# A change to a kernel

A Trainium2 kernel in Tile. Each change is traced through the code before it is run; then its result is given, and at the end why.

## The inputs

The reference program's inputs, by name, type and shape:

~~~text
x: float32 [16, 128, 512]
ctx_512: float32 [16, 128, 128]
L0_ffn_gate_weight: float32 [32, 512]
L0_ffn_e_bias: float32 [32]
L0_ffn_w1: float32 [32, 256, 512]
L0_ffn_w2: float32 [32, 512, 256]
L0_ffn_w3: float32 [32, 256, 512]
L0_ffn_shared_w1: float32 [256, 512]
L0_ffn_shared_w2: float32 [512, 256]
L0_ffn_shared_w3: float32 [256, 512]
~~~

## The kernel

This version passes the check below. Parts that the changes do not touch are left out, as marked.

~~~python
from contextlib import ExitStack, nullcontext
import concourse.bass as bass
import concourse.tile as tile
from concourse import mybir
from concourse.bass import ts
from concourse.masks import make_identity
from concourse._compat import with_exitstack
F32 = mybir.dt.float32
F16 = mybir.dt.float16
I32 = mybir.dt.int32
AF = mybir.ActivationFunctionType
ALU = mybir.AluOpType
AX = mybir.AxisListType
PSUM = bass.MemoryType.PSUM
DRAM = bass.MemoryType.DRAM
P = 128
EPS = 1e-5
HD = 16
G = 4
NG = 8
TOPK_GROUP = 4
SCALING = 2.5
LOWEST = -3.4e38
TOPK = 8
NW = 3
ROOM = [704, 660, 640, 628, 616, 608, 604, 600, 596, 584, 580, 560, 544, 540, 540, 536]
ROOM += [528, 520, 512, 512, 508, 500, 496, 492, 488, 480, 480, 472, 464, 460, 448, 440]
CAPS = (
    [704, 672] + [640] * 3 + [608] * 6 + [576] + [544] * 6 + [512] * 7 + [480] * 5 + [448] * 2
)
ORDER = [18, 0, 11, 1, 29, 2, 3, 4]
ORDER += [r for k in range(6) for r in (5 + k, 12 + k)]
ORDER += [*range(19, 29), 30, 31]
BIG = 32768
WARM = 18
FILL = {-1: 4, 0: 3}
# ... lines 37 to 52 left out
):
    nc = tc.nc
    B, S, D = x.shape
    E, _, ND, I = w1.shape
    NI = I // P
    KV = D // HD // G
    NT = B
    NTB = NT // 4
    TB = 512
    GE = E // NG
    begins = [sum(CAPS[r] for r in ORDER[:k]) for k in range(E + 1)]
    begin_of = {r: begins[k] for k, r in enumerate(ORDER)}
    NS = begins[E] // P
    const = ctx.enter_context(tc.tile_pool(name="const", bufs=1))
    xpool = ctx.enter_context(tc.tile_pool(name="xp", bufs=1))
    xnp = ctx.enter_context(tc.tile_pool(name="xnp", bufs=3))
    dram = ctx.enter_context(tc.tile_pool(name="dram", bufs=1, space=DRAM))
    ident = const.tile([P, P], F32, name="ident")
    xs = [xpool.tile([P, D], F32, tag=f"x{b}", name=f"x{b}") for b in range(B)]
    xnT = [
        xpool.tile([P, ND, TB], F32, tag=f"xnT{k}", name=f"xnT{k}") for k in range(NTB)
    ]
    def layernorm_stats(b, mv):
        st = xnp.tile([P, 6], F32, tag="st", name="st")
        nc.vector.bn_stats(st, xs[b])
        nc.vector.bn_aggr(mv[:, b, :], st)
    def layernorm_rstd(mv, rstd, eng):
        n = mv.shape[1]
        ve = xnp.tile([P, B], F32, tag="ve", name="ve")[:, 0:n]
        eng.tensor_scalar(ve, mv[:, :, 1], EPS, None, ALU.add)
        r = xnp.tile([P, B], I32, tag="r", name="r")[:, 0:n]
# ... lines 84 to 87 left out
        h = xnp.tile([P, B], F32, tag="h", name="h")[:, 0:n]
# ... lines 89 to 99 left out
    def normalized_T(b, mv, rstd, dst, ps_tr):
        xn = xnp.tile([P, D], F32, tag="xn", name="xn")
        nc.vector.tensor_scalar(
            xn, xs[b], mv[:, b, 0:1], rstd[:, b : b + 1], ALU.subtract, ALU.mult
        )
        tr = ps_tr.tile([P, ND, P], F32, tag="tr", name="tr")
        for k in range(ND):
            nc.tensor.transpose(tr[:, k, :], xn[:, ts(k, P)], ident)
        nc.scalar.copy(dst, tr)
        return xn
    rc = ctx.enter_context(tc.tile_pool(name="rc", bufs=1))
    fp = ctx.enter_context(tc.tile_pool(name="fp", bufs=2))
    sap = ctx.enter_context(tc.tile_pool(name="sap", bufs=1))
    mv1 = const.tile([P, B, 2], F32, name="mv1")
    rstd1 = const.tile([P, B], F32, name="rstd1")
    mv2 = const.tile([P, B, 2], F32, name="mv2")
    rstd2 = const.tile([P, B], F32, name="rstd2")
    logits = const.tile([P, NT, E], F32, name="logits")
    gw = const.tile([P, ND, E], F32, name="gw")
    eb = const.tile([P, E], F32, name="eb")
    sup = const.tile([P, 2, ND, I], F32, name="sup")
    sdn = const.tile([P, NI, D], F32, name="sdn")
    rows = dram.tile([NT * P, D + E], F32, name="rows")
    not_small = const.tile([1, 1], I32, name="not_small")
    token = const.tile([P, NS], I32, name="token")
    owner = const.tile([P, E], F32, name="owner")
    owner2 = const.tile([P, E - 1], F32, name="owner2")
    order = const.tile([1, E], I32, name="order")
    limit = const.tile([P, E], F32, name="limit")
    more = const.tile([1, 1], I32, name="more")
    def first_rstd(first, n, eng=nc.vector):
        bs = slice(first, first + n)
        layernorm_rstd(mv1[:, bs, :], rstd1[:, bs], eng)
    def iota(shape, pattern, mult, dtype, name, base=0):
        i = ints.tile(shape, I32, tag="i", name="i")
        nc.gpsimd.iota(i, pattern, base=base, channel_multiplier=mult)
        f = rc.tile(shape, dtype, name=name)
        nc.gpsimd.tensor_copy(f, i)
        return f
    def fixed(shape, dtype, name, value):
        t = rc.tile(shape, dtype, name=name)
        nc.gpsimd.memset(t, value)
        return t
    SYNC = mybir.DependencyInfo(mybir.DependencyClass.Sync, mybir.DependencyReason.DATA)
    ORDERED = {
# ... lines 145 to 150 left out
    in_order.enter_context(tc.manual_schedule(engines=ORDERED))
    table = const.tile([P, 1], F32, name="table")
    nc.vector.memset(table, 0.0)
    wz = const.tile([P, P], F32, name="wz")
    nc.vector.memset(wz, 0.0)
    make_identity(nc, ident)
    ints = ctx.enter_context(tc.tile_pool(name="ints", bufs=2))
# ... lines 158 to 165 left out
    before = fixed([P, P], F16, "before", 0.0)
# ... lines 167 to 173 left out
    for i in range(1, NG):
        nc.gpsimd.memset(tri[:, i, 0:i], 1.0)
    def second_rstd(first, n, eng=nc.vector):
        bs = slice(first, first + n)
        layernorm_rstd(mv2[:, bs, :], rstd2[:, bs], eng)
    xn2 = {}
    def gate_rows(b, eng):
        xn = xnp.tile([P, D], F32, tag="xn", name="xn")
        eng.tensor_scalar(
            xn, xs[b], mv2[:, b, 0:1], rstd2[:, b : b + 1], ALU.subtract, ALU.mult
        )
        nc.sync.dma_start(rows[ts(b, P), 0:D], xn)
        xn2[b] = xn
    def gate_turn(b, pool, tag="tr", copy=nc.scalar.copy):
        xn = xn2.pop(b)
        tr = pool.tile([P, ND, P], F32, tag=tag, name="tr")
        for k in range(ND):
            nc.tensor.transpose(tr[:, k, :], xn[:, ts(k, P)], ident)
        copy(xnT[b // 4][:, :, ts(b % 4, P)], tr)
    def gate_logits(b, ps_lg):
        cols = ts(b % 4, P)
        lg = ps_lg.tile([P, 2 * P], F32, tag="lg", name="lg")[:, 0:E]
        for k in range(ND):
            nc.tensor.matmul(
                lg,
                lhsT=xnT[b // 4][:, k, cols],
                rhs=gw[:, k, :],
                start=(k == 0),
                stop=(k == ND - 1),
            )
        nc.vector.tensor_copy(logits[:, b, :], lg)
    acts = [sap.tile([P, NI, TB], F32, name=f"sa{k}") for k in range(NTB)]
    def shared_up(k, i, bank, later, products):
        g, u = bank(), bank()
        sl = fp.tile([P, TB], F32, tag="ssl", name="ssl")
        for w, acc in ((0, g), (1, u)):
            for d in range(ND):
                nc.tensor.matmul(
                    acc,
                    lhsT=sup[:, w, d, ts(i, P)],
                    rhs=xnT[k][:, d, :],
                    start=(d == 0),
                    stop=(d == ND - 1),
                )
                if d == ND - 1 and w == 0:
                    later.append(lambda: nc.scalar.activation(sl, g, AF.Silu))
                if d == ND - 1 and w == 1:
                    products.append(
                        lambda: nc.vector.tensor_tensor(acts[k][:, i, :], sl, u, ALU.mult)
                    )
                yield
    HP = 2 * HD
    NJ = KV // 2
    quarter = [slice(4 * k, 4 * k + 4) for k in range(NTB)]
    def attention_small():
        with ExitStack() as ph:
            kpool = ph.enter_context(tc.tile_pool(name="kp", bufs=1))
            ap2 = ph.enter_context(tc.tile_pool(name="ap2", bufs=2))
            pp = ph.enter_context(tc.tile_pool(name="pp", bufs=5))
            ps_sc = ph.enter_context(tc.tile_pool(name="ps_sc", bufs=2, space=PSUM))
            ps_tr = ph.enter_context(tc.tile_pool(name="ps_tr", bufs=1, space=PSUM))
            ps_lg = ph.enter_context(tc.tile_pool(name="ps_lg", bufs=1, space=PSUM))
            ps_oT = ph.enter_context(tc.tile_pool(name="ps_oT", bufs=1, space=PSUM))
            ps_o = ph.enter_context(tc.tile_pool(name="ps_o", bufs=1, space=PSUM))
            qTs, ps, oTs, xqs = {}, {}, {}, {}
            cn = kpool.tile([P, B, KV * HD], F32, name="cn")
            cTs = kpool.tile([P, B, P], F32, name="cTs")
            def load_keys(k, eng):
                eng.dma_start(
                    cTs[:, quarter[k], :], cT[quarter[k]].rearrange("b e t -> e b t")
                )
            def load_values(k, eng):
                eng.dma_start(
                    cn[:, quarter[k], :], c[quarter[k]].rearrange("b t e -> t b e")
                )
# ... lines 249 to 256 left out
            for k in range(1, NTB):
# ... lines 258 to 261 left out
                if k == 1:
                    nc.sync.dma_start(gw, gwT)
                    nc.sync.dma_start(eb, e_bias.to_broadcast([P, E]))
            nc.sync.dma_start(sup[:, 0], sw1)
            nc.sync.dma_start(sup[:, 1], sw3)
            nc.sync.dma_start(sdn, sw2)
            warm = ps_o.tile([P, P], F32, tag="o", name="warm")
            def keep_warm(n):
                for _ in range(n):
                    nc.tensor.matmul(warm, lhsT=wz, rhs=wz, start=True, stop=True)
            keep_warm(WARM)
            nc.scalar.activation(table, table, AF.Exp)
            odd = kpool.tile([P, 2], F32, name="odd")
# ... lines 275 to 281 left out
            kzs = [kpool.tile([P, 4, 2, P], F32, name=f"kz{k}") for k in range(2)]
            vas = [kpool.tile([P, 4, KV, HP], F32, name=f"va{k}") for k in range(2)]
            def keys(k):
                for i in range(2):
                    to, of = kzs[k % 2][:, :, i, :], cTs[:, quarter[k], :]
                    if k == 0:
                        nc.scalar.activation(to, of, AF.Copy, scale=odd[:, i : i + 1])
                    else:
                        nc.gpsimd.tensor_scalar(to, of, odd[:, i : i + 1], None, ALU.mult)
            def fixed_values(k, eng):
                eng.memset(vas[k], 0.0)
                eng.memset(vas[k][:, :, :, HD : HD + 1], 1.0)
            def values_of(k):
                (nc.gpsimd.tensor_copy if k else nc.scalar.copy)(
                    vas[k % 2][:, :, :, 0:HD].rearrange("p b k d -> p (b k) d"),
                    cn[:, quarter[k], :].rearrange("p b (k d) -> p (b k) d", d=HD),
                )
            kn = kpool.tile([P, NTB, 4 * KV], F32, name="kn")
            def key_lengths(k):
                sq = kpool.tile([P, 4 * KV, HD], F32, tag="sq", name="sq")
                nc.scalar.activation(
                    sq.rearrange("p k d -> p (k d)"),
                    cn[:, quarter[k], :].rearrange("p b e -> p (b e)"),
                    AF.Square,
                )
                nc.vector.tensor_reduce(kn[:, k, :], sq, AX.X, ALU.add)
            km = kpool.tile([P, 1], F32, name="km")
            kTs = []
            def longest():
                nc.vector.tensor_reduce(km, kn, AX.XY, ALU.max)
            def longest_turned():
                kTs.append(ps_lg.tile([P, 2 * P], F32, tag="lg", name="kT")[0:1, 0:P])
                nc.tensor.transpose(kTs[0], km, ident)
            def compare_lengths():
                kmax = kpool.tile([1, 1], F32, name="kmax")
                nc.vector.tensor_reduce(kmax, kTs[0], AX.X, ALU.max)
                nc.vector.tensor_scalar(
                    not_small, kmax, 75.0**2 * HD / D, None, ALU.is_ge
                )
            def rows_of(b):
                xqs[b] = ap2.tile([P, G, KV, HD], F32, tag="xq", name="xq")
                nc.vector.tensor_scalar(
                    xqs[b].rearrange("p g k d -> p k g d"),
                    xs[b].rearrange("p (k g d) -> p k g d", g=G, d=HD),
                    mv1[:, b, 0:1],
                    rstd1[:, b : b + 1],
                    ALU.subtract,
                    ALU.mult,
                )
# ... lines 331 to 337 left out
            def queries(b):
                xn = xqs.pop(b)
                tr = ps_tr.tile([P, G, P], F32, tag="tr", name="tr")
                for g in range(G):
                    nc.tensor.transpose(
                        tr[:, g, :], xn[:, g].rearrange("p k d -> p (k d)"), ident
                    )
                qT = ap2.tile([P, G, P], F32, tag="qT", name="qT")
                nc.vector.tensor_copy(qT, tr)
                qTs[b] = qT
            def scores(b, i):
                scs = [
                    ps_sc.tile([P, 2, G, P], F32, tag="sc", name="sc") for _ in range(NJ // 2)
                ]
                for j in range(NJ):
                    rows = slice(j * HP, (j + 1) * HP)
                    nc.tensor.matmul(
                        scs[j // 2][:, j % 2],
                        lhsT=kzs[b // 4 % 2][rows, b % 4, i, :],
                        rhs=qTs[b][rows],
                        start=True,
                        stop=True,
                        tile_position=(j * HP, 0),
                    )
                for j, sc in enumerate(scs):
                    p = pp.tile([P, 2, G, P], F32, tag="p", name="p")
                    nc.scalar.activation(p, sc, AF.Exp, scale=1.0 / HD**0.5)
                    ps[b, i, 2 * j], ps[b, i, 2 * j + 1] = p[:, 0], p[:, 1]
            def values(b, i):
                oT = ps_oT.tile([P, G, P], F32, tag="oT", name="oT")
                for j in range(NJ):
                    nc.tensor.matmul(
                        oT[j * HP : (j + 1) * HP],
                        lhsT=vas[b // 4 % 2][:, b % 4, 2 * j + i, :],
                        rhs=ps.pop((b, i, j)),
                        start=True,
                        stop=True,
                        tile_position=(0, j * HP),
                    )
                t = ap2.tile([P, G, P], F32, tag="oTs", name="oTs")
                nc.vector.tensor_copy(t, oT)
                oTs[b, i] = t
            def added(b, i):
                t = oTs.pop((b, i))
                o = ps_o.tile([P, G, NJ, HP], F32, tag="o", name="o")
                for g in range(G):
                    nc.tensor.transpose(
                        o[:, g].rearrange("p j e -> p (j e)"), t[:, g, :], ident
                    )
                ri = ap2.tile([P, G, NJ], F32, tag="ri", name="ri")
                nc.vector.reciprocal(ri, o[:, :, :, HD])
                at = ap2.tile([P, G, NJ, HD], F32, tag="at", name="at")
                nc.vector.tensor_tensor(
                    at,
                    o[:, :, :, 0:HD],
                    ri.unsqueeze(3).to_broadcast([P, G, NJ, HD]),
                    ALU.mult,
                )
                part = xs[b].rearrange("p (j i g d) -> p i g j d", i=2, g=G, d=HD)[:, i]
                nc.gpsimd.tensor_tensor(part, part, at, ALU.add)
            parts_of = {}
            fold = kpool.tile([P, E], F32, name="fold")
            def fold_of():
                nc.vector.tensor_reduce(
                    fold, ident.rearrange("p (k e) -> p e k", e=E), AX.X, ALU.add
                )
            def gate_parts(b):
                lgT = ps_lg.tile([P, 2 * P], F32, tag="lg", name="lgT")
                for k in range(ND):
                    nc.tensor.matmul(
                        lgT[k * E : (k + 1) * E],
                        lhsT=gw[:, k, :],
                        rhs=xnT[b // 4][:, k, ts(b % 4 // 2, 2 * P)],
                        start=True,
                        stop=True,
                        tile_position=(0, k * E),
                    )
                parts_of[b] = ap2.tile([P, 2 * P], F32, tag="lgTs", name="lgTs")
                nc.scalar.copy(parts_of[b], lgT)
            def gate_sums(b):
                t = parts_of.pop(b)
                lg = ps_lg.tile([P, 2 * P], F32, tag="lg", name="lg2")[:, 0 : 2 * E]
                for i in range(2):
                    nc.tensor.matmul(
                        lg[:, ts(i, E)], lhsT=t[:, ts(i, P)], rhs=fold, start=True, stop=True
                    )
                nc.vector.tensor_copy(
                    logits[:, b : b + 2, :], lg.rearrange("p (b e) -> p b e", e=E)
                )
            items = [(b, i) for b in range(B) for i in range(2)]
            N = len(items)
            head, tail = {}, {}
            def at_head(n, f, *a):
                head.setdefault(n, []).append((f, a))
            def at_tail(n, f, *a):
                tail.setdefault(n, []).append((f, a))
# ... lines 434 to 453 left out
            for k in range(NTB):
                at_head(17 + k, key_lengths, k)
            at_head(21, longest)
            at_tail(21, longest_turned)
            at_tail(22, compare_lengths)
            turned, parts, sums = {}, {}, {}
            at_head(4, fold_of)
            step = 0
            for first, n in ((0, 4), (4, 4), (8, 2), (10, 2)):
                for b in range(first, first + n):
                    at_tail(2 * b + 4, layernorm_stats, b, mv2)
                done = 2 * (first + n - 1) + 4
                at_head(done + 1, second_rstd, first, n, nc.gpsimd)
                for b in range(first, first + n):
                    step = max(step + 1, done + 3)
                    at_head(step, gate_rows, b, nc.gpsimd)
                    turned[step + (2 if b < 10 else 1)] = b
                    if b % 2 and b < 10:
                        parts[step + 3], sums[step + 4] = b - 1, b - 1
            at_tail(28, layernorm_stats, 12, mv2)
            at_head(30, layernorm_stats, 13, mv2)
            at_head(30, second_rstd, 12, 2, nc.gpsimd)
            at_tail(31, gate_rows, 12, nc.vector)
            queries(0)
            keep_warm(FILL[-1])
            for n in range(N):
                for f, a in head.get(n, ()):
                    f(*a)
                scores(*items[n])
                if n == 1:
                    queries(1)
                if n > 0:
                    values(*items[n - 1])
                if n in parts:
                    gate_parts(parts[n])
                if n % 2 == 0 and 0 < n // 2 < B - 1:
                    queries(n // 2 + 1)
                keep_warm(FILL.get(n, 0))
                if n in sums:
                    gate_sums(sums[n])
                if n > 1:
                    added(*items[n - 2])
                if n in turned:
                    gate_turn(turned[n], ps_tr)
                for f, a in tail.get(n, ()):
                    f(*a)
            gu = ps_sc.tile([P, 2, G, P], F32, tag="sc", name="gu")
            banks = iter([gu[:, i].rearrange("p g s -> p (g s)") for i in range(2)])
            later, products = [], []
            matmuls = shared_up(0, 0, lambda: next(banks), later, products)
            def filler(n):
                for _ in range(n):
                    next(matmuls)
            added(*items[N - 2])
            values(*items[N - 1])
            gate_rows(13, nc.vector)
            gate_turn(12, ps_tr)
            added(*items[N - 1])
            gate_turn(13, ps_tr)
            layernorm_stats(14, mv2)
            gate_parts(10)
            filler(1)
            gate_sums(10)
            nc.scalar.activation(table, table, AF.Sigmoid)
            layernorm_stats(15, mv2)
# ... lines 519 to 521 left out
            filler(2)
            gate_rows(15, nc.vector)
            gate_rows(14, nc.vector)
            gate_sums(12)
            gate_turn(15, ps_tr)
            gate_turn(14, ps_o, "o", nc.vector.tensor_copy)
            filler(1)
            gate_parts(14)
            gate_sums(14)
            filler(3)
            return later, products
    def attention_general():
        for b in range(B):
            nc.sync.dma_start(xs[b], x[b])
        with ExitStack() as ph:
            ps_tr = ph.enter_context(tc.tile_pool(name="ps_tr", bufs=1, space=PSUM))
            kpool = ph.enter_context(tc.tile_pool(name="kp", bufs=1))
            ap2 = ph.enter_context(tc.tile_pool(name="ap2", bufs=2))
            ap3 = ph.enter_context(tc.tile_pool(name="ap3", bufs=3))
            ps_sc = ph.enter_context(tc.tile_pool(name="ps_sc", bufs=3, space=PSUM))
            ps_pT = ph.enter_context(tc.tile_pool(name="ps_pT", bufs=2, space=PSUM))
            ps_o = ph.enter_context(tc.tile_pool(name="ps_o", bufs=2, space=PSUM))
            NKB = 2
            kbds = []
            for i in range(NKB):
                kb = kpool.tile([P, ND, 2 * G, P], F32, tag=f"kbd{i}", name=f"kbd{i}")
                (nc.gpsimd if i else nc.vector).memset(kb, 0.0)
                kbds.append(kb)
            def load_bd(b):
                src = cT[b].rearrange("(n k d) t -> d k n t", n=ND, k=2)
                for j in range(2 * G):
                    nc.sync.dma_start(
                        kbds[b % NKB][j * HD : (j + 1) * HD, :, j, :], src[:, j // G]
                    )
# ... lines 556 to 560 left out
            def prepare(b):
                if b > 0:
                    load_bd(b)
                cv = ap3.tile([P, KV * HD], F32, tag="cv", name="cv")
                nc.sync.dma_start(cv, c[b])
                va = ap3.tile([P, KV, HD + 1], F32, tag="va", name="va")
# ... lines 567 to 570 left out
                qT = ap2.tile([P, ND, P], F32, tag="qT", name="qT")
                normalized_T(b, mv1, rstd1, qT, ps_tr)
                qTs[b], vas[b] = qT, va
            def scores(b, k):
                sc = ps_sc.tile([P, G, P], F32, tag="sc", name="sc")
                nc.tensor.matmul(
                    sc,
                    lhsT=qTs[b][:, k // 2, :],
                    rhs=kbds[b % NKB][:, k // 2, (k % 2) * G : (k % 2 + 1) * G, :],
                    start=True,
                    stop=True,
                )
                mx = ap3.tile([P, G], F32, tag="mx", name="mx")
                nc.vector.tensor_reduce(mx, sc, AX.X, ALU.max)
                ex = ap3.tile([P, G, P], F32, tag="ex", name="ex")
                nc.vector.tensor_tensor(
                    ex, sc, mx.unsqueeze(2).to_broadcast([P, G, P]), ALU.subtract
                )
                nc.scalar.activation(ex, ex, AF.Exp, scale=1.0 / HD**0.5)
                scs[b, k] = ex
            def transposed(b, k):
                ex = scs.pop((b, k))
                pp = ps_pT.tile([P, G, P], F32, tag="pp", name="pp")
                for g in range(G):
                    nc.tensor.transpose(pp[:, g, :], ex[:, g, :], ident)
                pT = ap3.tile([P, G, P], F32, tag="pT", name="pT")
                nc.scalar.copy(pT, pp)
                pTs[b, k] = pT
            HK = KV // 2
            def values(b, k):
                pT = pTs.pop((b, k))
                if k % HK == 0:
                    os[b] = ps_o.tile([P, HK, G, HD + 1], F32, tag="o", name="o")
                o = os[b]
                for g in range(G):
                    nc.tensor.matmul(
                        o[:, k % HK, g, :],
                        lhsT=pT[:, g, :],
                        rhs=vas[b][:, k, :],
                        start=True,
                        stop=True,
                    )
                if k % HK == HK - 1:
                    of = o.rearrange("p k g e -> p (k g) e")
                    ri = ap2.tile([P, HK * G], F32, tag="ri", name="ri")
                    nc.vector.reciprocal(ri, of[:, :, HD])
                    at = ap2.tile([P, HK * G, HD], F32, tag="at", name="at")
                    nc.vector.tensor_tensor(
                        at,
                        of[:, :, 0:HD],
                        ri.unsqueeze(2).to_broadcast([P, HK * G, HD]),
                        ALU.mult,
                    )
                    half = xs[b][:, ts(k // HK, HK * G * HD)]
                    nc.gpsimd.tensor_tensor(
                        half, half, at.rearrange("p h d -> p (h d)"), ALU.add
                    )
# ... lines 628 to 639 left out
        with ExitStack() as ph:
            ps_lg = ph.enter_context(tc.tile_pool(name="ps_lg", bufs=1, space=PSUM))
            ps_tr = ph.enter_context(tc.tile_pool(name="ps_tr", bufs=1, space=PSUM))
            for b in range(B):
                layernorm_stats(b, mv2)
            second_rstd(0, B)
            for b in range(B):
                gate_rows(b, nc.vector)
                gate_turn(b, ps_tr)
                gate_logits(b, ps_lg)
    def all_weights(comb):
        with tc.tile_pool(name="rt", bufs=1) as rt:
            def new(shape, name):
                return rt.tile(shape, F32, tag=name, name=name)
# ... lines 654 to 659 left out
            NQ = NT * NG
# ... lines 661 to 717 left out
    def rest():
        with ExitStack() as ctx:
            keep = ctx.enter_context(tc.tile_pool(name="keep", bufs=1))
            wp = ctx.enter_context(tc.tile_pool(name="wp", bufs=2))
            comb = keep.tile([P, NT, E], F32, name="comb")
            nc.sync.dma_start(comb, rows.rearrange("(t p) d -> p t d", p=P)[:, :, D:])
            full = [P, NT, E]
            past = keep.tile(full, F32, name="past")
# ... lines 726 to 732 left out
            with tc.tile_pool(name="ps_tr", bufs=2, space=PSUM) as ps_tr:
                for b in range(B):
                    nc.sync.dma_start(xs[b], out[b])
                    xn2[b] = xnp.tile([P, D], F32, tag="xn", name="xn")
                    nc.sync.dma_start(xn2[b], rows[ts(b, P), 0:D])
                    gate_turn(b, ps_tr)
            def expert_sum(up, dn, e=None):
                for k in range(NTB):
                    a = wp.tile([P, NI, TB], F32, tag="a", name="a")
                    for i in range(NI):
                        gu = [ps_gu.tile([P, TB], F32, tag="gu", name="gu") for _ in range(2)]
                        for w in range(2):
                            for d in range(ND):
                                nc.tensor.matmul(
                                    gu[w],
                                    lhsT=up[:, w, d, ts(i, P)],
                                    rhs=xnT[k][:, d, :],
                                    start=(d == 0),
                                    stop=(d == ND - 1),
                                )
                        sl = wp.tile([P, TB], F32, tag="sl", name="sl")
                        nc.scalar.activation(sl, gu[0], AF.Silu)
                        nc.vector.tensor_tensor(a[:, i, :], sl, gu[1], ALU.mult)
                    for b in range(4 * k, 4 * k + 4):
                        y = ps_y.tile([P, D], F32, tag="y", name="y")
                        for i in range(NI):
                            nc.tensor.matmul(
                                y,
                                lhsT=a[:, i, ts(b % 4, P)],
                                rhs=dn[:, i, :],
                                start=(i == 0),
                                stop=(i == NI - 1),
                            )
                        if e is None:
                            nc.vector.tensor_tensor(xs[b], y, xs[b], ALU.add)
                        else:
                            nc.vector.scalar_tensor_tensor(
                                xs[b], y, comb[:, b, e : e + 1], xs[b], ALU.mult, ALU.add
                            )
# ... lines 772 to 777 left out
            with tc.If(flag > 0):
                attention_general()
                all_weights(comb)
                with ExitStack() as ph:
                    ps_gu = ph.enter_context(tc.tile_pool(name="ps_gu", bufs=4, space=PSUM))
                    ps_y = ph.enter_context(tc.tile_pool(name="ps_y", bufs=2, space=PSUM))
                    expert_sum(sup, sdn)
            with ExitStack() as ph:
                ps_gu = ph.enter_context(tc.tile_pool(name="ps_gu", bufs=4, space=PSUM))
                ps_y = ph.enter_context(tc.tile_pool(name="ps_y", bufs=2, space=PSUM))
                for e in range(E):
                    up = wp.tile([P, 2, ND, I], F32, tag="up", name="up")
                    dn = wp.tile([P, NI, D], F32, tag="dn", name="dn")
# ... lines 791 to 795 left out
    def slot_tokens(b, sr, sq, tile_q, tok, oh, engine, meanwhile=()):
        n = tile_q.shape[1]
        hr = oh.tile([P, TOPK, P], F16, tag="hr", name="hr")
        hq = oh.tile([P, TOPK, n], F16, tag="hq", name="hq")
# ... lines 800 to 806 left out
        ht = oh.tile([P, TOPK, P], F16, tag="ht", name="ht")
# ... lines 808 to 822 left out
    def finish_tokens(token, tok, oh):
        empty = oh.tile(list(tok.shape), F32, tag="empty", name="empty")
        nc.vector.tensor_scalar(empty, tok, 0.5, float(2 * NT * P), ALU.is_lt, ALU.mult)
        nc.vector.scalar_tensor_tensor(token, tok, -1.0, empty, ALU.add, ALU.add)
    def experts(ups, in_order, later, products):
# ... lines 828 to 830 left out
        wp = ctx.enter_context(tc.tile_pool(name="wp", bufs=1))
        wup = [wp.tile([P, 2, ND, I], F32, name=f"wup{r}") for r in range(NW)]
        wdn = [wp.tile([P, NI, D], F32, name=f"wdn{r}") for r in range(NW)]
        NG_BUF = 8
        xgs = [wp.tile([P, D + E], F32, name=f"xg{r}") for r in range(NG_BUF)]
        for t in xgs:
            nc.gpsimd.memset(t, 0.0)
        ranked = wp.tile([E, 2, E + 1], F32, name="ranked")
        rank_at = wp.tile([E, E], F32, name="rank_at")
# ... lines 840 to 845 left out
        in_next = wp.tile([P, E - 1], F32, name="in_next")
# ... lines 847 to 850 left out
        outside = wp.tile([P, E - 1], F32, name="outside")
# ... lines 852 to 854 left out
        token2 = wp.tile([P, E - 1], I32, name="token2")
        ps_y = ctx.enter_context(tc.tile_pool(name="ps_y", bufs=1, space=PSUM))
        ps_z = ctx.enter_context(tc.tile_pool(name="ps_z", bufs=1, space=PSUM))
        ps_gu = ctx.enter_context(tc.tile_pool(name="ps_gu", bufs=2, space=PSUM, side="right"))
        ps_rt = early.enter_context(tc.tile_pool(name="ps_rt", bufs=1, space=PSUM))
        ps_sm = early.enter_context(tc.tile_pool(name="ps_sm", bufs=2, space=PSUM))
        oh = early.enter_context(tc.tile_pool(name="oh", bufs=2))
        tok = ps_rt.tile([P, NS], F32, tag="tok", name="tok")
        last = []
# ... lines 864 to 879 left out
        def bank():
            return ps_gu.tile([P, TB], F32, tag="gu", name="gu")
        def all_ups():
            for k, i in ups:
                yield from shared_up(k, i, bank, later, products)
        matmuls = all_ups()
        def up_matmuls(n):
            for _ in range(n):
                next(matmuls, None)
        def route():
            rt = early.enter_context(tc.tile_pool(name="rt", bufs=1))
            def new(shape, name, dtype=F32, home=None):
                return rt.tile(shape, dtype, tag=home or name, name=name)
# ... lines 893 to 904 left out
            NQ = NT * NG
# ... lines 906 to 975 left out
            small = ps_sm.tile([P, 512], F32, tag="small", name="count")
# ... lines 977 to 1006 left out
            rank = ps_rt.tile([P, NT, E], F32, tag="rank", name="rank")
            nc.tensor.matmul(rank, lhsT=before, rhs=sel, start=True, stop=False)
            for b in range(NT - 1):
# ... lines 1010 to 1016 left out
                if b == 3:
                    small2 = ps_sm.tile([P, 512], F32, tag="small", name="places")
# ... lines 1019 to 1082 left out
            def flags():
                over = new([1, E], "over")
                nc.vector.tensor_copy(over, count[0:1])
                nc.vector.tensor_tensor(over, over, cap[0:1], ALU.subtract)
                most = new([1, 1], "most")
                nc.vector.tensor_reduce(most, over, AX.X, ALU.max)
                nc.vector.scalar_tensor_tensor(
                    more, most, float(ROOM[0]), not_small, ALU.is_gt, ALU.max
                )
                nc.vector.tensor_tensor(owner2, owner[:, 1:], owner[:, : E - 1], ALU.subtract)
                nc.vector.tensor_tensor(owner2, owner2, in_next, ALU.mult)
                nc.vector.tensor_tensor(owner2, owner2, owner[:, : E - 1], ALU.add)
            def weights():
                nc.vector.scalar_tensor_tensor(
                    comb,
                    comb,
                    SCALING,
                    sm.unsqueeze(2).to_broadcast([P, NT, E]),
                    ALU.mult,
                    ALU.mult,
                )
                nc.sync.dma_start(rows.rearrange("(t p) d -> p t d", p=P)[:, :, D:], comb)
            return sr, sq, weights, flags
        def shared_down(b):
            y = (ps_y, ps_z)[b % 2].tile([P, D], F32, tag="y", name="y")
            for i in range(NI):
                nc.tensor.matmul(
                    y,
                    lhsT=acts[b // 4][:, i, ts(b % 4, P)],
                    rhs=sdn[:, i, :],
                    start=(i == 0),
                    stop=(i == NI - 1),
                )
            products.append(lambda: add_down(b, y))
        def add_down(b, y):
            nc.vector.tensor_tensor(xs[b], y, xs[b], ALU.add)
            nc.sync.dma_start(out[b], xs[b])
        sr, sq, weights, flags = route()
        downs = iter(range(B))
        held = []
# ... lines 1123 to 1158 left out
        ps_x = ctx.enter_context(tc.tile_pool(name="ps_x", bufs=2, space=PSUM))
        tp = ctx.enter_context(tc.tile_pool(name="tp", bufs=3))
        pieces = []
        for k in range(E):
# ... lines 1163 to 1166 left out
            else:
                pieces.append((k, first, end))
        def parts(j):
            for n, (k, first, end) in enumerate(pieces):
                a, b = max(first, j * P), min(end, (j + 1) * P)
                if a < b:
                    yield n, a - j * P, b - j * P, a - first
        xg, yws = {}, {}
        wt = wp.tile([P, NS], F32, name="wt")
        def gather(j):
            t = xgs[j % NG_BUF]
            nc.gpsimd.indirect_dma_start(
                out=t,
                out_offset=None,
                in_=rows[:, :],
                in_offset=bass.IndirectOffsetOnAxis(ap=token[:, j : j + 1], axis=0),
                bounds_check=NT * P - 1,
                oob_is_err=False,
            )
            xg[j] = t
        H = P // 2
        NX = 4
        def turn(js):
            trs = [
                ps_x.tile([P, 2, 2, ND, H], F32, tag="trx", name="trx")
# ... lines 1192 to 1208 left out
        def turned(j, tr, copy):
# ... lines 1210 to 1225 left out
            own = tp.tile([P, E], F32, tag="own", name="own")
# ... lines 1227 to 1234 left out
        def up(n, i, w, banks):
# ... lines 1236 to 1238 left out
            acc = banks[w] = pool.tile([P, TB], F32, tag=("y" if pool is ps_z else "gu"), name="gu")
# ... lines 1240 to 1247 left out
            if w == 0:
                banks[2] = tp.tile([P, TB], F32, tag="sl", name="sl")
# ... lines 1250 to 1254 left out
        def columns(a, b):
            m = next(m for m in (P, P // 2, P // 4) if a % m == b % m == 0)
            while a < b:
                yield a, a + m
                a += m
        sent = {}
        def send(j, k, a, b):
# ... lines 1262 to 1274 left out
            for of in sent.get(k - 1, []):
                tc.add_manual_dep(ins, of.name, SYNC, reason="the place before")
            sent[k].append(ins)
        waiting = []
        def down(j, ps_y=ps_y):
            y = ps_y.tile([P, D], F32, tag="y", name="y")
# ... lines 1281 to 1295 left out
            yws[j] = tp.tile([P, D], F32, tag="yw", name="yw", bufs=4)
# ... lines 1297 to 1311 left out
        def gather_next():
            nonlocal n_gathered
            while n_gathered < min(NS, n_turned + NG_BUF):
                gather(n_gathered)
                n_gathered += 1
        def turn_next(n):
            nonlocal n_turned
            js = range(n_turned, min(n_turned + n, NS))
            gather_next()
            turn(js)
            n_turned += len(js)
        def slices_of(n):
            end = pieces[n][2]
            return -(-end // P), end // P
# ... lines 1326 to 1368 left out
):
# ... lines 1370 to 1372 left out
    def rows_inner(w):
        w = np.asarray(w)
        *lead, rows, k = w.shape
        w = w.reshape(*lead, rows, k // P, P)
        n = len(lead)
        return np.ascontiguousarray(w.transpose(*range(n), n + 2, n + 1, n))
# ... lines 1379 to 1394 left out
    for name, a in ins.items():
        arrays[f"in_{name}_dram"] = a
        args.append(
            nc.dram_tensor(
# ... lines 1399 to 1401 left out
    args.append(
        nc.dram_tensor("out_0_dram", ins["x"].shape, F32, kind="ExternalOutput").ap()
# ... lines 1404 to 1409 left out
~~~

## The check

Each version is built for the chip and then run in the instruction-level simulator with its race detector on. The run must end, and the outputs must be finite and agree with the reference within bounds. A version can fail by a data race, a semaphore race, a deadlock, NaN or inf, wrong values, a read of memory that it has not written, or a refusal by the build. The simulator fills memory that was never written with NaN and refuses most reads of bytes that still belong to an earlier tile. Tile gives a tile its slot at its first write; tiles of one tag take their slots in the order in which the code first writes them, while other ready work may be reordered; a deadlock over slots is found when the kernel is built. The race detector takes semaphore waits and drains, with what follows from them, as order. Queue order serves between TensorE's matmuls and transposes, except in the row-tile case below; on another engine it does not order a compute instruction's write after an earlier compute instruction's read, whatever the distance. It also counts as data races, when nothing orders them, two engines on one PSUM bank and 32-partition quadrant, reads included; two matmuls from different row tiles of one tiling mode into one bank and quadrant; and two Pool instructions in which different Q7 cores both read or both write the same 16 partitions, the cores being counted from each operand's start partition. A wait on an engine's compute instruction covers its earlier compute instructions. Most reads of SBUF or PSUM bytes last written under another tensor's name are refused, padding included.

## Change 1, to the kernel above

~~~diff
--- before.py
+++ after.py
@@ -184,9 +184,8 @@
         )
         nc.sync.dma_start(rows[ts(b, P), 0:D], xn)
         xn2[b] = xn
-    def gate_turn(b, pool, tag="tr", copy=nc.scalar.copy):
+    def gate_turn(b, tr, copy=nc.scalar.copy):
         xn = xn2.pop(b)
-        tr = pool.tile([P, ND, P], F32, tag=tag, name="tr")
         for k in range(ND):
             nc.tensor.transpose(tr[:, k, :], xn[:, ts(k, P)], ident)
         copy(xnT[b // 4][:, :, ts(b % 4, P)], tr)
@@ -231,10 +230,9 @@
             ap2 = ph.enter_context(tc.tile_pool(name="ap2", bufs=2))
             pp = ph.enter_context(tc.tile_pool(name="pp", bufs=5))
             ps_sc = ph.enter_context(tc.tile_pool(name="ps_sc", bufs=2, space=PSUM))
-            ps_tr = ph.enter_context(tc.tile_pool(name="ps_tr", bufs=1, space=PSUM))
+            ps_x = ph.enter_context(tc.tile_pool(name="ps_x", bufs=1, space=PSUM))
             ps_lg = ph.enter_context(tc.tile_pool(name="ps_lg", bufs=1, space=PSUM))
             ps_oT = ph.enter_context(tc.tile_pool(name="ps_oT", bufs=1, space=PSUM))
-            ps_o = ph.enter_context(tc.tile_pool(name="ps_o", bufs=1, space=PSUM))
             qTs, ps, oTs, xqs = {}, {}, {}, {}
             cn = kpool.tile([P, B, KV * HD], F32, name="cn")
             cTs = kpool.tile([P, B, P], F32, name="cTs")
@@ -265,7 +263,7 @@
             nc.sync.dma_start(sup[:, 0], sw1)
             nc.sync.dma_start(sup[:, 1], sw3)
             nc.sync.dma_start(sdn, sw2)
-            warm = ps_o.tile([P, P], F32, tag="o", name="warm")
+            warm = ps_lg.tile([P, 2 * P], F32, tag="lg", name="warm")[:, 0:P]
             def keep_warm(n):
                 for _ in range(n):
                     nc.tensor.matmul(warm, lhsT=wz, rhs=wz, start=True, stop=True)
@@ -335,36 +333,55 @@
             layernorm_stats(1, mv1)
             keys(0)
             values_of(0)
+            H = P // 2
+            halves = [slice(h * H, (h + 1) * H) for h in range(2)]
+            def transposes(*sets):
+                x = ps_x.tile([P, 2, 2, 2, P], F32, tag="x", name="x")
+                for s, (of, split, _) in enumerate(sets):
+                    for k in range(4):
+                        for h, rows in enumerate(halves):
+                            if split:
+                                to = x[:, h, :, s, ts(k, P // 4)]
+                                by = ident[rows, rows].rearrange("p (a b) -> p a b", a=2)
+                            else:
+                                to = x[:, h, k // 2, s, ts(k % 2, H)]
+                                by = ident[rows, rows]
+                            nc.tensor.matmul(
+                                to,
+                                lhsT=of[rows, k, :],
+                                rhs=by,
+                                start=True,
+                                stop=True,
+                                is_transpose=True,
+                                tile_position=(h * H, 0),
+                            )
+                for s, (_, _, then) in enumerate(sets):
+                    then(x[:, :, :, s])
             def queries(b):
-                xn = xqs.pop(b)
-                tr = ps_tr.tile([P, G, P], F32, tag="tr", name="tr")
-                for g in range(G):
-                    nc.tensor.transpose(
-                        tr[:, g, :], xn[:, g].rearrange("p k d -> p (k d)"), ident
-                    )
-                qT = ap2.tile([P, G, P], F32, tag="qT", name="qT")
-                nc.vector.tensor_copy(qT, tr)
-                qTs[b] = qT
+                xn = xqs.pop(b).rearrange("p g k d -> p g (k d)")
+                def then(x):
+                    qTs[b] = ap2.tile([P, 2, 2, P], F32, tag="qT", name="qT")
+                    nc.vector.tensor_copy(qTs[b], x)
+                return xn, False, then
             def scores(b, i):
-                scs = [
-                    ps_sc.tile([P, 2, G, P], F32, tag="sc", name="sc") for _ in range(NJ // 2)
-                ]
+                scs = [ps_sc.tile([P, 2, TB], F32, tag="sc", name="sc") for _ in range(NJ // 2)]
+                qT = qTs[b].rearrange("p h r s -> p (h r s)")
                 for j in range(NJ):
                     rows = slice(j * HP, (j + 1) * HP)
                     nc.tensor.matmul(
                         scs[j // 2][:, j % 2],
                         lhsT=kzs[b // 4 % 2][rows, b % 4, i, :],
-                        rhs=qTs[b][rows],
+                        rhs=qT[rows],
                         start=True,
                         stop=True,
                         tile_position=(j * HP, 0),
                     )
                 for j, sc in enumerate(scs):
-                    p = pp.tile([P, 2, G, P], F32, tag="p", name="p")
+                    p = pp.tile([P, 2, TB], F32, tag="p", name="p")
                     nc.scalar.activation(p, sc, AF.Exp, scale=1.0 / HD**0.5)
                     ps[b, i, 2 * j], ps[b, i, 2 * j + 1] = p[:, 0], p[:, 1]
             def values(b, i):
-                oT = ps_oT.tile([P, G, P], F32, tag="oT", name="oT")
+                oT = ps_oT.tile([P, TB], F32, tag="oT", name="oT")
                 for j in range(NJ):
                     nc.tensor.matmul(
                         oT[j * HP : (j + 1) * HP],
@@ -375,26 +392,38 @@
                         tile_position=(0, j * HP),
                     )
                 t = ap2.tile([P, G, P], F32, tag="oTs", name="oTs")
-                nc.vector.tensor_copy(t, oT)
+                nc.vector.tensor_copy(
+                    t.rearrange("p g (h s) -> p h g s", h=2),
+                    oT.rearrange("p (h g s) -> p h g s", h=2, g=G),
+                )
                 oTs[b, i] = t
-            def added(b, i):
-                t = oTs.pop((b, i))
-                o = ps_o.tile([P, G, NJ, HP], F32, tag="o", name="o")
-                for g in range(G):
-                    nc.tensor.transpose(
-                        o[:, g].rearrange("p j e -> p (j e)"), t[:, g, :], ident
-                    )
-                ri = ap2.tile([P, G, NJ], F32, tag="ri", name="ri")
+            def add(b, i, o):
+                ri = ap2.tile([P, NJ, G], F32, tag="ri", name="ri")
                 nc.vector.reciprocal(ri, o[:, :, :, HD])
-                at = ap2.tile([P, G, NJ, HD], F32, tag="at", name="at")
+                at = ap2.tile([P, NJ, G, HD], F32, tag="at", name="at")
                 nc.vector.tensor_tensor(
                     at,
                     o[:, :, :, 0:HD],
-                    ri.unsqueeze(3).to_broadcast([P, G, NJ, HD]),
+                    ri.unsqueeze(3).to_broadcast([P, NJ, G, HD]),
                     ALU.mult,
                 )
-                part = xs[b].rearrange("p (j i g d) -> p i g j d", i=2, g=G, d=HD)[:, i]
+                part = xs[b].rearrange("p (j i g d) -> p i j g d", i=2, g=G, d=HD)[:, i]
                 nc.gpsimd.tensor_tensor(part, part, at, ALU.add)
+            def added(b, i):
+                return (
+                    oTs.pop((b, i)),
+                    True,
+                    lambda x: add(b, i, x.rearrange("p h r (g e) -> p (h r) g e", e=HP)),
+                )
+            def turn_of(b):
+                def then(x):
+                    nc.scalar.copy(
+                        xnT[b // 4][:, :, ts(b % 4, P)].rearrange(
+                            "p (r k) (h s) -> p h r k s", r=2, h=2
+                        ),
+                        x.rearrange("p h r (k s) -> p h r k s", k=2),
+                    )
+                return xn2.pop(b).rearrange("p (k d) -> p k d", d=P), False, then
             parts_of = {}
             fold = kpool.tile([P, E], F32, name="fold")
             def fold_of():
@@ -458,58 +487,67 @@
             at_tail(22, compare_lengths)
             turned, parts, sums = {}, {}, {}
             at_head(4, fold_of)
-            step = 0
-            for first, n in ((0, 4), (4, 4), (8, 2), (10, 2)):
-                for b in range(first, first + n):
+            for first in range(0, 12, 3):
+                for b in range(first, first + 3):
                     at_tail(2 * b + 4, layernorm_stats, b, mv2)
-                done = 2 * (first + n - 1) + 4
-                at_head(done + 1, second_rstd, first, n, nc.gpsimd)
-                for b in range(first, first + n):
-                    step = max(step + 1, done + 3)
-                    at_head(step, gate_rows, b, nc.gpsimd)
-                    turned[step + (2 if b < 10 else 1)] = b
-                    if b % 2 and b < 10:
-                        parts[step + 3], sums[step + 4] = b - 1, b - 1
+                at_head(2 * first + 9, second_rstd, first, 3, nc.gpsimd)
+            for b in range(11):
+                n = min(2 * b + 13, b + 21)
+                turned[n] = b
+                at_head(max(n - 3, b + 19 if b > 8 else 0), gate_rows, b, nc.gpsimd)
+            at_head(30, gate_rows, 11, nc.gpsimd)
+            for b in range(0, 8, 2):
+                parts[2 * b + 16], sums[2 * b + 17] = b, b
+            parts[31] = 8
             at_tail(28, layernorm_stats, 12, mv2)
             at_head(30, layernorm_stats, 13, mv2)
             at_head(30, second_rstd, 12, 2, nc.gpsimd)
             at_tail(31, gate_rows, 12, nc.vector)
-            queries(0)
+            transposes(queries(0))
             keep_warm(FILL[-1])
             for n in range(N):
                 for f, a in head.get(n, ()):
                     f(*a)
                 scores(*items[n])
                 if n == 1:
-                    queries(1)
+                    transposes(queries(1))
                 if n > 0:
                     values(*items[n - 1])
                 if n in parts:
                     gate_parts(parts[n])
+                sets = []
                 if n % 2 == 0 and 0 < n // 2 < B - 1:
-                    queries(n // 2 + 1)
+                    sets.append(queries(n // 2 + 1))
+                if n > 1:
+                    sets.append(added(*items[n - 2]))
+                if n in turned:
+                    sets.append(turn_of(turned[n]))
+                if sets:
+                    transposes(*sets)
                 keep_warm(FILL.get(n, 0))
                 if n in sums:
                     gate_sums(sums[n])
-                if n > 1:
-                    added(*items[n - 2])
-                if n in turned:
-                    gate_turn(turned[n], ps_tr)
                 for f, a in tail.get(n, ()):
                     f(*a)
-            gu = ps_sc.tile([P, 2, G, P], F32, tag="sc", name="gu")
-            banks = iter([gu[:, i].rearrange("p g s -> p (g s)") for i in range(2)])
+            gu = ps_sc.tile([P, 2, TB], F32, tag="sc", name="gu")
+            banks = iter([gu[:, i] for i in range(2)])
             later, products = [], []
             matmuls = shared_up(0, 0, lambda: next(banks), later, products)
             def filler(n):
                 for _ in range(n):
                     next(matmuls)
-            added(*items[N - 2])
+            transposes(added(*items[N - 2]), turn_of(11))
             values(*items[N - 1])
+            gate_sums(8)
             gate_rows(13, nc.vector)
-            gate_turn(12, ps_tr)
-            added(*items[N - 1])
-            gate_turn(13, ps_tr)
+            both = ps_x.tile([P, 2, ND, P], F32, tag="x", name="tr")
+            tr, o = both[:, 0], both[:, 1]
+            gate_turn(12, tr)
+            last = oTs.pop(items[N - 1])
+            for g in range(G):
+                nc.tensor.transpose(o[:, g], last[:, g, :], ident)
+            add(*items[N - 1], o.rearrange("p g (j e) -> p j g e", e=HP))
+            gate_turn(13, tr)
             layernorm_stats(14, mv2)
             gate_parts(10)
             filler(1)
@@ -523,8 +561,8 @@
             gate_rows(15, nc.vector)
             gate_rows(14, nc.vector)
             gate_sums(12)
-            gate_turn(15, ps_tr)
-            gate_turn(14, ps_o, "o", nc.vector.tensor_copy)
+            gate_turn(15, tr)
+            gate_turn(14, o, nc.vector.tensor_copy)
             filler(1)
             gate_parts(14)
             gate_sums(14)
@@ -645,7 +683,7 @@
             second_rstd(0, B)
             for b in range(B):
                 gate_rows(b, nc.vector)
-                gate_turn(b, ps_tr)
+                gate_turn(b, ps_tr.tile([P, ND, P], F32, tag="tr", name="tr"))
                 gate_logits(b, ps_lg)
     def all_weights(comb):
         with tc.tile_pool(name="rt", bufs=1) as rt:
@@ -735,7 +773,7 @@
                     nc.sync.dma_start(xs[b], out[b])
                     xn2[b] = xnp.tile([P, D], F32, tag="xn", name="xn")
                     nc.sync.dma_start(xn2[b], rows[ts(b, P), 0:D])
-                    gate_turn(b, ps_tr)
+                    gate_turn(b, ps_tr.tile([P, ND, P], F32, tag="tr", name="tr"))
             def expert_sum(up, dn, e=None):
                 for k in range(NTB):
                     a = wp.tile([P, NI, TB], F32, tag="a", name="a")
~~~

### Trace

1. The hunks, in order.
- `gate_turn` takes a ready PSUM view `tr` instead of a pool and tag.
- `ps_tr` and `ps_o` (one bank each) become `ps_x`, bufs=1, tag "x".
- `warm` moves from tag "o" in `ps_o` to tag "lg" in `ps_lg` (bufs=1).
- New `transposes`: tile `x` [P,2,2,2,P], two row tiles at `(h*H, 0)`; `queries` returns a set; `qT` becomes [P,2,2,P]; `sc`, `p`, `oT` flatten to TB columns.
- The `oTs` copy is permuted; `added` splits into `add` and a set; new `turn_of`.
- New schedule for `second_rstd`, `gate_rows`, `turned`, `parts`, `sums`; new tail with `both`, `tr`, `o`.
- `gate_turn(15, tr)`, `gate_turn(14, o, ...)`.
- Two outer callers allocate "tr" themselves, same shape.

2. Sizes and PSUM space. `TB = 512` over `NTB = NT // 4`, and the turns up to b=15, give B=16, N=32. `cTs` holds KV*HD=128 rows, so KV=8, D=512, ND=4, NJ=4, HP=32; `lgT[k*E:(k+1)*E]` gives E=32. `x` is 2*2*2*128 fp32 = 4 KiB, two banks. `both` is 2*4*128 fp32, also 4 KiB. Total: `ps_sc` 2x2=4, `ps_x` 2, `ps_lg` 1, `ps_oT` 1: eight banks, as before (4+1+1+1+1).

3. Do the two row tiles meet in a bank? The Trainium skill, "PSUM — Partial Sum Buffer", says different row tiles may not write one bank at once. In `x[:, h, ...]` the offset is h*512 + r*256 + s*128 + column. So h=0 lands in elements 0..511 (bank 0) and h=1 in 512..1023 (bank 1). Every h=0 matmul has row tile 0, every h=1 matmul row tile 64. The index `h` in first place closes this. The full 128-row transposes into `both` come on a fresh tile after release of the last `x`.

4. Are the transposes shaped right? Unsplit: `lhsT=of[rows,k,:]` is [64,128], `by` is [64,64] with start partition h*64, out [128,64] at `x[:,h,k//2,s,ts(k%2,64)]`. Split: `by` is [64,2,32], out `x[:,h,:,s,ts(k,32)]` is [128,2,32], column a*32+b to r=a, column k*32+b. Each set fills all 2*2*128 elements of its s. Many `start=True` writes share a bank, but none accumulates, so cleared bits lose no data. Whether a 64-row transpose with a two-run output is legal: the Trainium skill does not say. The call passes `is_transpose=True` with fp32 in and out, which fits the PSUM write rule.

5. Layouts. `qT` columns are (h, r, k%2, t') = (h, g, t'), token h*64+t'. Scores and `oT` keep that order. The copy maps `(h g s)` into `t[p, g, (h s)]`, restoring token order. The split transpose takes `t` rows 64h+32a+b, that is j=2h+a, e=b, into x[token, h, a, s, g*32+e]. `"p h r (g e) -> p (h r) g e"` merges h (step 512) with r (step 256, count 2): 512=2*256, so j=(h r) has step 256. `add` then has [j, g, e], matching `"p i j g d"`. In `turn_of`, x[d, h, r, k2*64+t'] goes to `xnT` chunk (r k), token (h s). The values agree.

6. Is s ever 2? `x` has room for s=0,1. `turned` keys: b=0..8 give 13,15,...,29 (b=8: min(29,29)); b=9: min(31,30)=30; b=10: min(33,31)=31. Odd n puts no `queries` into `sets`. At n=30, n//2=15 is not below 15, so no `queries`. At most two sets occur; `then` reads only its own s.

7. Schedule of the gate. `second_rstd` runs at heads 9, 15, 21, 27, after stats at tails up to 8, 14, 20, 26. Stats for b at tail 2b+4 follow `added(b,1)` at n=2b+3. `gate_rows` heads: b=0..8 at 10,12,...,26; b=9 at 28; b=10 at 29; b=11 at 30. Test: b=3 at 16 needs head 15; b=6 at 22 needs 21; b=9 at 28 needs 27. All met. Tag "xn" has 3 slots: at n=28, b=8,9 are live (7 turned at 27); at 29, b=8,9,10, with 8 turned later in trip 29; at 30, b=9,10,11; tail 31, b=11,12; then 13 after `turn_of(11)`. Never more than three. `parts[16]` needs b=0,1, turned at 13 and 15; `parts[28]` needs 6,7, turned at 25 and 27; `parts[31]` needs 8,9, turned at 29 and 30. The `lgTs` tile for 8 is consumed by `gate_sums(8)` in the tail.

8. Does `warm` hold the only "lg" slot against a later tile? Its writes: `keep_warm(WARM)`, `keep_warm(FILL[-1])`, and `keep_warm(3)` at n=0; `FILL.get(n,0)` is 0 afterwards. The next "lg" tile is `lgT` at n=16, so `warm` is released long before. Further "lg" tiles: `lg2` at 17, `lgT` 20, `lg2` 21, `kT` at tail 21 (read at tail 22), `lgT` 24, `lg2` 25, `lgT` 28, `lg2` 29, `lgT` 31, then those of the tail. Each is read before the next is written.

9. Single slot of "x". Trip n writes `x`, then its readers follow in code: the VectorE copy, `add`, the ScalarE copy. None waits on a later TensorE instruction. Trip 1: `transposes(queries(1))` precedes `values(0,0)` and, for the slot, waits only for the copy of `qT(0)`. `qT` (2 slots): qT(2) at n=2 needs qT(0), last read by scores at n=1. At n=2, `qT(1)` is live through n=3; qT(3) at n=4 follows. No cycle appears.

10. Two engines on one bank. At n=13, `add` reads s=0 on VectorE and `turn_of` reads s=1 on ScalarE; both span both banks and all quadrants of `x`. The PSUM page of the Trainium skill counts read against read as a collision. Tile serializes any same-bank pair of two engines within one tensor, and both views come from the one tile `x`, so the ScalarE copy is made to wait. In the tail, `tr` is bank 0 and `o` bank 1. `gate_turn(13, tr)` rewrites `tr` after the ScalarE read of turn 12, a tracked write-after-read. `gate_turn(14, o)` follows the VectorE reads in `add`, likewise tracked.

11. Tail values. `o[:, g]` is the transpose of `last[:, g, :]`, columns (j e); `"p g (j e) -> p j g e"` matches `add`. `added(items[30])` uses `oTs` written at n=31, and `oTs(31)` is written by `values` before `last` is popped. `gate_parts(10)` needs b=10 (turned at 31) and b=11 (tail), both earlier. Lines 519 to 521 and 434 to 453, which produce `xqs` and `gate_parts(12)`, are left out; `queries` is called on the same trips as before.

12. Access-pattern depth. The `turn_of` copy has free dims h, r, k, s: four on each side, within the 4-D operand layout that the Trainium skill, "SBUF — State Buffer", describes. The source has steps 512, 256, 64, 1; the destination 64, 1024, 512, 1. The `at` product reads [j,g,16], three dims. No later dim steps a whole partition row.

13. Weighing. No certain fault was found in layout, slots, banks or ordering. The open point is a build refusal of the tiled, split-output transpose or of the four-dim ScalarE copy, which no printed line shows. The riskiest new access is the pair of row tiles writing `x`, closed by `to = x[:, h, ...]` placing h on the bank axis; next is the VectorE and ScalarE pair on `x`, ordered because both read one tile. The forecast is a pass.

Verdict before the run: it passes the check (chance of passing: 70 in 100).

### Result

The version passed the check. It also gave the right result on a Trainium2 chip.

## Why change 1 passed

A near version deadlocked:

~~~text
DeadlockException: Deadlock detected!
Tile tr_1935 (needed by I-1941, InstMatmult from kernel.py::549) is waiting for a slot of tag 'x' of pool 'ps_x' (bufs=1); all of that tag's slots are held by tr_1934.
If the tiles on a line above must be live at the same time, raise bufs= for their tag or give some of them another tag.
  line 1444, in kernel: with tile.TileContext(nc) as tc:
~~~

From that version to this one:

~~~diff
--- before.py
+++ after.py
@@ -541,7 +541,6 @@
             gate_sums(8)
             gate_rows(13, nc.vector)
-            tr, o = (
-                ps_x.tile([P, 2, ND, P], F32, tag="x", name="tr")[:, k] for k in range(2)
-            )
+            both = ps_x.tile([P, 2, ND, P], F32, tag="x", name="tr")
+            tr, o = both[:, 0], both[:, 1]
             gate_turn(12, tr)
             last = oTs.pop(items[N - 1])
~~~

The easiest place to break was the tail of `attention_small`, where the old `ps_tr` and `ps_o` both became `ps_x`, which has bufs=1 and the single tag "x". `tr` and `o` are live together: `tr` is written by `gate_turn(12, tr)`, `o` by the four transposes of `last`, and `tr` again by `gate_turn(13, tr)`.

The rule comes from the code and the message: tiles that are live together cannot outnumber the bufs of their tag. The line `both = ps_x.tile([P, 2, ND, P], F32, tag="x", name="tr")` makes one allocation of 2*4*128 fp32, 4 KiB per partition. `both[:, 0]` and `both[:, 1]` are its two banks, so one slot suffices.

The near version called `ps_x.tile` once per `k`, which gave two tiles of tag "x". The message has tr_1935 waiting for the slot that tr_1934 holds. Counting on from the hunk, which starts at line 541 of the near version, line 549 is `nc.tensor.transpose(o[:, g], last[:, g, :], ident)`, so I-1941 is a transpose into `o[:, g]`, tr_1935 is `o` and tr_1934 is `tr`. tr_1934 cannot be released before `gate_turn(13, tr)` and `gate_turn(15, tr)`, and `gate_turn(15, tr)` needs `gate_rows(15, nc.vector)`, which reads `xs[15]` after `add(*items[N - 1], ...)` has updated it from `o`. So `tr` waits for `o` while `o` waits for the slot of `tr`. Tile found the cycle while building, so no program reached a chip.

The other risk, two row tiles in one bank, is closed by `h` being the first free index of `x`.

The trace in hindsight. Steps 3 and 10 hold: `h` on the bank axis, and `tr`, `o` as two banks. Step 9 tested the single "x" slot only for the loop trips; no step asked whether `tr` and `o` need two slots, although step 2 counted `both` as one tile. Steps 2 and 11 rested on shapes and lines left out (`cT`, the producers of `xqs`, `gate_parts(12)`). Step 10 rested on Tile's ordering of two engines within one tile. The build, the race detector and the chip run settle the doubts of steps 4, 12 and 13: the split-output tiled transpose and the four-dim ScalarE copy are accepted and give right values.

To carry over. When two PSUM pools are merged into one bufs=1 tag, list the views that are live together and check that they are slices of one `tile()` call, not one call each.
